# A change to a kernel

A Trainium2 kernel in raw Bass. Each change is traced through the code before it is run; then its result is given, and at the end why.

## The inputs

The reference program's inputs, by name, type and shape:

~~~text
r_bottom_output: float32 [512, 128]
ids: int32 [512, 26]
tbl_0: float32 [125000, 128]
tbl_1: float32 [1000, 128]
tbl_2: float32 [1000, 128]
tbl_3: float32 [12500, 128]
tbl_4: float32 [1000, 128]
tbl_5: float32 [1000, 128]
tbl_6: float32 [12500, 128]
tbl_7: float32 [1250, 128]
tbl_8: float32 [12500, 128]
tbl_9: float32 [12500, 128]
tbl_10: float32 [12500, 128]
tbl_11: float32 [1000, 128]
tbl_12: float32 [1250, 128]
tbl_13: float32 [1000, 128]
tbl_14: float32 [1000, 128]
tbl_15: float32 [12500, 128]
tbl_16: float32 [1000, 128]
tbl_17: float32 [12500, 128]
tbl_18: float32 [1250, 128]
tbl_19: float32 [12500, 128]
tbl_20: float32 [12500, 128]
tbl_21: float32 [1250, 128]
tbl_22: float32 [1000, 128]
tbl_23: float32 [1000, 128]
tbl_24: float32 [1000, 128]
tbl_25: float32 [1000, 128]
W_top1: float32 [479, 512]
b_top1: float32 [512]
W_top2: float32 [512, 256]
b_top2: float32 [256]
W_top3: float32 [256, 1]
~~~

## The kernel

This version passes the check below.

~~~python
import concourse.bass as bass
from concourse import mybir
from contextlib import ExitStack
BATCH, DIM, TABLES = 512, 128, 26
FEATURES = TABLES + 1
SLOTS = 32
TILE = 128
TILES = BATCH // TILE
HID1, HID2 = 512, 256
TURN = 4
STRIPS = 4
STRIP_ITEMS = TILE // STRIPS
BANDS = (FEATURES - 1) // 2
FIRSTS_PER_CHUNK = 9
CHUNKS = FEATURES // FIRSTS_PER_CHUNK
CHUNK_ROWS = FIRSTS_PER_CHUNK * BANDS
BIAS_ROW = CHUNK_ROWS
SMALL = [1, 2, 4, 5, 11, 13, 14, 16, 22, 23, 24, 25]
BIG = [7, 12]
BIG_COUPLES = [2]
PICKED = SMALL[:4] + BIG + SMALL[4:]
PICKS = len(PICKED)
COUPLES = PICKS // 2
GATHERED = [f for f in range(TABLES) if f not in PICKED]
ORDER = PICKED + GATHERED
SMALL_ROWS, BIG_ROWS = 1000, 1250
RPP, BIG_RPP = -(-SMALL_ROWS // 128), -(-BIG_ROWS // 128)
RAWS = 3
WARM_UP = 14
HALF = RPP // 2
FIRST_G = 1 + PICKS
TURNS = [list(range(i, min(i + TURN, FEATURES))) for i in range(FIRST_G, FEATURES, TURN)]
NT = len(TURNS)
def rpp(i):
    return BIG_RPP if i // 2 in BIG_COUPLES else RPP
def places(i):
    half = rpp(i) // 2
    return list(range(half, rpp(i))) + list(range(1, half)) + [0]
def dve_onehots(j):
    return sum((2 if k == 0 else 1) * (rpp(2 * k) - 1) for k in range(j))
def act_onehots(j):
    return sum(2 if k == 0 else 1 for k in range(j))
AFTER_PICK = {2: [(0, 0)], 3: [(0, 1)], 4: [(0, 2)], 6: [(1, 0)], 7: [(1, 1)], 8: [(1, 2)], 10: [(2, 0)], 11: [(2, 1)],
              13: [(2, 2)]}
TAIL_TURNS = [(3, 0), ("z", 0), (3, 1), ("z", 1), (3, 2), ("z", 2), ("z", 3)]
TURN_ORDER = [rows for i in range(PICKS) for rows in AFTER_PICK.get(i, [])] + TAIL_TURNS
PLACE = {what: n for n, what in enumerate(TURN_ORDER)}
BY_ACT = [n < len(TURN_ORDER) - len(TAIL_TURNS) for n in range(len(TURN_ORDER))]
COPIES = [BY_ACT[:n + 1].count(BY_ACT[n]) for n in range(len(TURN_ORDER))]
def dlrm_tower(nc, bottom_turned, ids, picked_ids, picked, tables, w1, w2, b2, w3, out):
    f32, f32r, i32 = mybir.dt.float32, mybir.dt.float32r, mybir.dt.int32
    ALU, ACT = mybir.AluOpType, mybir.ActivationFunctionType
    with ExitStack() as ctx:
        def sb(name, shape, dt=f32):
            return ctx.enter_context(nc.sbuf_tensor(name, shape, dt))
        def ps(name, shape):
            return ctx.enter_context(nc.psum_tensor(name, shape, f32))
        def sem(name):
            return ctx.enter_context(nc.semaphore(name))
        ids_all = sb("ids_all", [128, TILES, TABLES], i32)
        ids_wide = [sb(f"ids_wide{i}", [128, 2, BATCH], i32) for i in range(2)]
        row_int = sb("row_int", [128, RPP + BIG_RPP], i32)
        row_of = sb("row_of", [128, RPP + BIG_RPP])
        minus_row = sb("minus_row", [128, RPP + BIG_RPP])
        distance = sb("distance", [128, 2, BATCH])
        table_raw = [sb(f"table_raw{i}", [128, BIG_RPP, DIM]) for i in range(RAWS)]
        table_hi = [sb(f"table_hi{i}", [128, BIG_RPP, DIM], f32r) for i in range(2)]
        table_lo = [sb(f"table_lo{i}", [128, BIG_RPP, DIM], f32r) for i in range(2)]
        onehot = [sb(f"onehot{i}", [128, RPP, 2, BATCH], f32r) for i in range(2)]
        bottom_t = sb("bottom_t", [128, BATCH])
        rows = [sb(f"rows{i}", [128, FEATURES - FIRST_G, DIM]) for i in range(2)]
        features = sb("features", [128, BATCH // 2, FEATURES, 2])
        grams = sb("grams", [128, FEATURES - 1 + BANDS, SLOTS])
        bands = [sb(f"bands{i}", [128, CHUNKS, CHUNK_ROWS]) for i in range(2)]
        pairs = [sb(f"pairs{i}", [128, CHUNKS, TILE]) for i in range(2)]
        ident = sb("ident", [128, 128])
        with nc.sbuf_tensor("onehot_far", [128, BIG_RPP - RPP, 2, BATCH], f32r) as onehot_far:
            pass
        w1_sb = sb("w1_sb", [128, CHUNKS + 1, HID1])
        w2_sb = sb("w2_sb", [128, HID1 // 128, HID2])
        b2_sb = sb("b2_sb", [128, HID2 // 128])
        w3_sb = sb("w3_sb", [128, HID2 // 128])
        h1 = sb("h1", [128, HID1 // 128, TILE])
        h2 = sb("h2", [128, HID2 // 128, TILE])
        y_sb = distance[0:1, 0, :]
        turn_ps = [ps(f"turn_ps{i}", [128, TURN, TILE]) for i in range(2)]
        prod_ps = [ps(f"prod_ps{i}", [128, STRIP_ITEMS, SLOTS]) for i in range(2)]
        mlp_ps = [ps(f"mlp_ps{i}", [128, 4, TILE]) for i in range(2)]
        pick_ps = mlp_ps
        def first_row(i):
            return RPP if rpp(i) > RPP else 0
        def onehot_of(i, c):
            if c < RPP:
                return onehot[i // 2 % 2][:, c, :, :]
            return onehot_far[:, c - RPP, :, :]
        ids_in = sem("ids_in")
        first_wide_in = sem("first_wide_in")
        wide_in = [sem(f"wide_in{i}") for i in range(2)]
        first_half_in = sem("first_half_in")
        first_hi_ready = sem("first_hi_ready")
        first_lo_ready = sem("first_lo_ready")
        table_in = [sem(f"table_in{i}") for i in range(RAWS)]
        bottom_in = sem("bottom_in")
        w1_in = sem("w1_in")
        mlp_in = sem("mlp_in")
        rows_in = [[sem(f"rows_in{i}_{g}") for g in range(NT)] for i in range(2)]
        ident_zero = sem("ident_zero")
        ident_ready = sem("ident_ready")
        row_int_ready = sem("row_int_ready")
        row_of_ready = sem("row_of_ready")
        minus_row_ready = sem("minus_row_ready")
        distance_ready = sem("distance_ready")
        onehot_act = sem("onehot_act")
        hi_ready = sem("hi_ready")
        lo_ready = sem("lo_ready")
        onehot_ready = sem("onehot_ready")
        picked_done = sem("picked_done")
        picks_ready = sem("picks_ready")
        fills_ready = sem("fills_ready")
        warm_ready = sem("warm_ready")
        bottom_ready = sem("bottom_ready")
        turned = sem("turned")
        turn_dve = sem("turn_dve")
        turn_act = sem("turn_act")
        prods_done = sem("prods_done")
        grams_ready = sem("grams_ready")
        bands_ready = sem("bands_ready")
        h1_done = sem("h1_done")
        h1_ready = sem("h1_ready")
        h2_done = sem("h2_done")
        h2_ready = sem("h2_ready")
        y_done = sem("y_done")
        y_ready = sem("y_ready")
        out_done = sem("out_done")
        block = ctx.enter_context(nc.Block())
        @block.sync
        def _(sp):
            sp.dma_start(ids_all[:], ids).then_inc(ids_in, 16)
            sp.dma_start(table_raw[0][:, HALF:RPP, :], picked[0][:, HALF:RPP, :]).then_inc(first_half_in, 16)
            sp.dma_start(table_raw[0][:, 0:HALF, :], picked[0][:, 0:HALF, :]).then_inc(table_in[0], 16)
            sp.dma_start(ids_wide[0][:, 1, :], picked_ids[0][1].partition_broadcast(128)).then_inc(wide_in[0], 16)
            for i in range(1, PICKS):
                if i % 2 == 1 and i + 1 < PICKS:
                    j = (i + 1) // 2
                    if j >= 2:
                        sp.wait_ge(onehot_ready, dve_onehots(j - 1))
                        sp.wait_ge(distance_ready, act_onehots(j - 1))
                    sp.dma_start(ids_wide[j % 2][:], picked_ids[j].partition_broadcast(128)).then_inc(wide_in[j % 2], 16)
                if i >= RAWS:
                    sp.wait_ge(lo_ready, i - RAWS + 1)
                    sp.wait_ge(hi_ready, i - RAWS + 1)
                sp.dma_start(table_raw[i % RAWS][:, 0:rpp(i), :], picked[i]).then_inc(table_in[i % RAWS], 16)
                if i == 2:
                    sp.dma_start(bottom_t[:], bottom_turned).then_inc(bottom_in, 16)
            sp.wait_ge(picked_done, 2 * BIG_COUPLES[-1] + 2)
            for c in range(CHUNKS + 1):
                sp.dma_start(w1_sb[:, c, :], w1[128 * c:128 * c + 128, :]).then_inc(w1_in, 16)
            sp.dma_start(w2_sb[:], w2.rearrange("(c p) n -> p c n", p=128)).then_inc(mlp_in, 16)
            sp.dma_start(b2_sb[:], b2).then_inc(mlp_in, 16)
            sp.dma_start(w3_sb[:], w3).then_inc(mlp_in, 16)
            sp.wait_ge(y_ready, TILES)
            sp.dma_start(out.rearrange("b n -> n b"), y_sb).then_inc(out_done, 16)
            sp.wait_ge(out_done, 16)
        @block.gpsimd
        def _(pool):
            nc.gpsimd.iota(row_int[:, 0:RPP], pattern=[[1, RPP]], base=0, channel_multiplier=RPP
                           ).then_inc(row_int_ready, 1)
            nc.gpsimd.iota(row_int[:, RPP:], pattern=[[1, BIG_RPP]], base=0, channel_multiplier=BIG_RPP
                           ).then_inc(row_int_ready, 1)
            nc.gpsimd.memset(ident[:], 0.0).then_inc(ident_zero, 1)
            pool.wait_ge(ident_zero, 1)
            nc.gpsimd.affine_select(out=ident[:], in_=ident[:], compare_op=ALU.not_equal, fill=1.0, base=0,
                                    pattern=[[-1, 128]], channel_multiplier=1).then_inc(ident_ready, 1)
            pool.wait_ge(ids_in, 16)
            for t in range(TILES):
                for g, turn in enumerate(TURNS):
                    if t >= 2:
                        pool.wait_ge(turned, PLACE[(t - 2, g)] + 1)
                    for slot in turn:
                        table = ORDER[slot - 1]
                        nc.gpsimd.indirect_dma_start(
                            out=rows[t % 2][:, slot - FIRST_G, :], out_offset=None, in_=tables[table],
                            in_offset=bass.IndirectOffsetOnAxis(ap=ids_all[:, t, table:table + 1], axis=0),
                        ).then_inc(rows_in[t % 2][g], 16)
        def copy_turned(engine_copy, n):
            what, part = TURN_ORDER[n]
            if what == "z":
                return engine_copy(pairs[part % 2][0:CHUNK_ROWS, :, :], turn_ps[n % 2][0:CHUNK_ROWS, 0:CHUNKS, :])
            slots = TURNS[part]
            dst = features[:, bass.ts(what, TILE // 2), slots[0]:slots[-1] + 1, :].rearrange("p b f i -> p f b i")
            return engine_copy(dst, turn_ps[n % 2][:, 0:len(slots), :].rearrange("p f (b i) -> p f b i", i=2))
        @block.vector
        def _(dve):
            def low_half(i, begin, end):
                return nc.vector.tensor_tensor(table_lo[i % 2][:, begin:end, :], table_raw[i % RAWS][:, begin:end, :],
                                               table_hi[i % 2][:, begin:end, :].bitcast(f32), ALU.subtract)
            def pick_operands(i):
                j = i // 2
                if i == 0:
                    dve.wait_ge(first_wide_in, 16)
                elif i == 1 or i % 2 == 0:
                    dve.wait_ge(wide_in[j % 2], 16 * (j // 2 + 1))
                if i % 2 == 0 and j >= 2:
                    dve.wait_ge(picked_done, 2 * (j - 1))
                for c in places(i)[:-1]:
                    row = row_of[:, first_row(i) + c:first_row(i) + c + 1]
                    if j == 0:
                        nc.vector.tensor_scalar(onehot[0][:, c, i, :], ids_wide[0][:, i, :], row,
                                                None, ALU.is_equal).then_inc(onehot_ready, 1)
                    elif i % 2 == 0:
                        nc.vector.tensor_scalar(onehot_of(i, c), ids_wide[j % 2][:], row,
                                                None, ALU.is_equal).then_inc(onehot_ready, 1)
                if i == 0:
                    dve.wait_ge(first_half_in, 16)
                    dve.wait_ge(first_hi_ready, 1)
                    low_half(0, HALF, RPP).then_inc(first_lo_ready, 1)
                dve.wait_ge(table_in[i % RAWS], 16 * (i // RAWS + 1))
                dve.wait_ge(hi_ready, i + 1)
                if i >= 2:
                    dve.wait_ge(picked_done, i - 1)
                low_half(i, 0, HALF if i == 0 else rpp(i)).then_inc(lo_ready, 1)
            def turn_out(n):
                dve.wait_ge(turned, n + 1)
                copy_turned(nc.vector.tensor_copy, n).then_inc(turn_dve, 1)
            def grams_out(t):
                dve.wait_ge(prods_done, t + 1)
                by_second = prod_ps[t % 2][:].rearrange("p m c -> p c m")
                if t >= 1:
                    dve.wait_ge(bands_ready, 2 * t)
                nc.vector.transpose(grams[:, 0:FEATURES - 1, :], by_second[:, 1:FEATURES, :]
                                    ).then_inc(grams_ready, 1)
                nc.vector.transpose(grams[:, FEATURES - 1:, :], by_second[:, 0:BANDS, :]
                                    ).then_inc(grams_ready, 1)
            nc.vector.memset(h1[:, 0, :], 0.0).then_inc(warm_ready, 1)
            dve.wait_ge(row_int_ready, 2)
            nc.vector.tensor_copy(row_of[:], row_int[:]).then_inc(row_of_ready, 1)
            for i in range(2):
                nc.vector.memset(pairs[i][96:128, :, :], 1.0).then_inc(fills_ready, 1)
                nc.vector.memset(prod_ps[i][:], 0.0).then_inc(fills_ready, 1)
            dve.wait_ge(row_of_ready, 1)
            for i in range(PICKS):
                pick_operands(i)
            dve.wait_ge(fills_ready, 4)
            grams_out(0)
            turn_out(PLACE[(3, 0)])
            turn_out(PLACE[("z", 0)])
            grams_out(1)
            turn_out(PLACE[(3, 1)])
            turn_out(PLACE[("z", 1)])
            grams_out(2)
            turn_out(PLACE[(3, 2)])
            turn_out(PLACE[("z", 2)])
            grams_out(3)
            turn_out(PLACE[("z", 3)])
        @block.scalar
        def _(act):
            def table_high(i):
                j = i // 2
                minus = minus_row[:, first_row(i):first_row(i) + 1]
                if i == 0:
                    act.wait_ge(first_wide_in, 16)
                elif i == 1 or i % 2 == 0:
                    act.wait_ge(wide_in[j % 2], 16 * (j // 2 + 1))
                if i % 2 == 0 and j >= 1:
                    act.wait_ge(onehot_act, act_onehots(j))
                if j == 0:
                    nc.scalar.activation(distance[:, i, :], ids_wide[0][:, i, :], ACT.Abs, bias=minus
                                         ).then_inc(distance_ready, 1)
                elif i % 2 == 0:
                    nc.scalar.activation(distance[:], ids_wide[j % 2][:], ACT.Abs, bias=minus
                                         ).then_inc(distance_ready, 1)
                if i == 0:
                    act.wait_ge(first_half_in, 16)
                    nc.scalar.copy(table_hi[0][:, HALF:RPP, :], table_raw[0][:, HALF:RPP, :]
                                   ).then_inc(first_hi_ready, 1)
                act.wait_ge(table_in[i % RAWS], 16 * (i // RAWS + 1))
                if i >= 2:
                    act.wait_ge(picked_done, i - 1)
                end = HALF if i == 0 else rpp(i)
                nc.scalar.copy(table_hi[i % 2][:, 0:end, :], table_raw[i % RAWS][:, 0:end, :]).then_inc(hi_ready, 1)
                if j == 0:
                    act.wait_ge(distance_ready, i + 1)
                    nc.scalar.activation(onehot[0][:, 0, i, :], distance[:, i, :], ACT.Relu, bias=1.0, scale=-4.0
                                         ).then_inc(onehot_act, 1)
                elif i % 2 == 0:
                    act.wait_ge(distance_ready, act_onehots(j + 1))
                    if j >= 2:
                        act.wait_ge(picked_done, 2 * (j - 1))
                    nc.scalar.activation(onehot[j % 2][:, 0, :, :], distance[:], ACT.Relu, bias=1.0, scale=-4.0
                                         ).then_inc(onehot_act, 1)
            def pick_out(i):
                act.wait_ge(picked_done, i + 1)
                nc.scalar.copy(features[:, :, 1 + i, :],
                               pick_ps[i % 2][:].rearrange("p a (b i) -> p (a b) i", i=2)
                               ).then_inc(picks_ready, 1)
            def turn_out(n):
                act.wait_ge(turned, n + 1)
                copy_turned(nc.scalar.copy, n).then_inc(turn_act, 1)
            def bands_out(t):
                gram = grams[:]
                for half, (begin, end) in enumerate(((0, 1), (1, CHUNKS))):
                    act.wait_ge(grams_ready, 2 * t + half + 1)
                    band = bass.AP(gram.tensor, gram.offset + (SLOTS + 1) * FIRSTS_PER_CHUNK * begin,
                                   [gram.ap[0], [SLOTS + 1, FIRSTS_PER_CHUNK * (end - begin)], [SLOTS, BANDS]])
                    nc.scalar.copy(bands[t % 2][:, begin:end, :].rearrange("p q (f d) -> p (q f) d", d=BANDS), band
                                   ).then_inc(bands_ready, 1)
            def h1_out(t, bank):
                act.wait_ge(h1_done, 2 * t + bank + 1)
                nc.scalar.activation(h1[:, 2 * bank:2 * bank + 2, :], mlp_ps[bank][:, 0:2, :], ACT.Relu
                                     ).then_inc(h1_ready, 1)
            def h2_out(t, bank):
                act.wait_ge(h2_done, 2 * t + bank + 1)
                nc.scalar.activation(h2[:, bank, :], mlp_ps[bank][:, 2, :], ACT.Relu, bias=b2_sb[:, bank:bank + 1]
                                     ).then_inc(h2_ready, 1)
            def y_out(t):
                act.wait_ge(y_done, t + 1)
                nc.scalar.copy(y_sb[:, bass.ts(t, TILE)], mlp_ps[0][0:1, 3, :]).then_inc(y_ready, 1)
            act.dma_start(ids_wide[0][:, 0, :], picked_ids[0][0].partition_broadcast(128)).then_inc(first_wide_in, 16)
            act.wait_ge(row_int_ready, 2)
            nc.scalar.activation(minus_row[:], row_int[:], ACT.Copy, scale=-1.0).then_inc(minus_row_ready, 1)
            act.wait_ge(minus_row_ready, 1)
            for i in range(PICKS + 2):
                if i < PICKS:
                    table_high(i)
                if i == 3:
                    act.wait_ge(bottom_in, 16)
                    nc.scalar.copy(features[:, :, 0, :], bottom_t[:].rearrange("p (b i) -> p b i", i=2)).then_inc(bottom_ready, 1)
                for rows_of in AFTER_PICK.get(i - 2, []):
                    turn_out(PLACE[rows_of])
                if 1 <= i <= PICKS:
                    pick_out(i - 1)
            act.wait_ge(fills_ready, 4)
            act.wait_ge(mlp_in, 48)
            act.wait_ge(onehot_act, act_onehots(COUPLES))
            bands_out(0)
            bands_out(1)
            h1_out(0, 0)
            h1_out(0, 1)
            h2_out(0, 0)
            h2_out(0, 1)
            y_out(0)
            bands_out(2)
            h1_out(1, 0)
            h1_out(1, 1)
            h2_out(1, 0)
            h2_out(1, 1)
            y_out(1)
            bands_out(3)
            h1_out(2, 0)
            h1_out(2, 1)
            h2_out(2, 0)
            h2_out(2, 1)
            y_out(2)
            h1_out(3, 0)
            h1_out(3, 1)
            h2_out(3, 0)
            h2_out(3, 1)
            y_out(3)
        @block.tensor
        def _(pe):
            def pick(i):
                if i == 0:
                    pe.wait_ge(first_hi_ready, 1)
                else:
                    pe.wait_ge(hi_ready, i + 1)
                if i >= 2:
                    pe.wait_ge(picks_ready, i - 1)
                acc = pick_ps[i % 2][:].rearrange("p a b -> p (a b)")
                for n, c in enumerate(places(i)):
                    if i == 0 and n == HALF:
                        pe.wait_ge(hi_ready, 1)
                    before = dve_onehots(i // 2) + (RPP - 1 if i == 1 else 0)
                    if c == 0:
                        pe.wait_ge(onehot_act, i + 1 if i < 2 else act_onehots(i // 2 + 1))
                    elif i % 2 == 0 or i == 1:
                        pe.wait_ge(onehot_ready, before + n + 1)
                    nc.tensor.matmul(acc, table_hi[i % 2][:, c, :], onehot_of(i, c)[:, i % 2, :],
                                     start=(n == 0), stop=False)
                if i == 0:
                    pe.wait_ge(first_lo_ready, 1)
                else:
                    pe.wait_ge(lo_ready, i + 1)
                for n, c in enumerate(places(i)):
                    if i == 0 and n == HALF:
                        pe.wait_ge(lo_ready, 1)
                    last = nc.tensor.matmul(acc, table_lo[i % 2][:, c, :], onehot_of(i, c)[:, i % 2, :],
                                            start=False, stop=(n == rpp(i) - 1))
                last.then_inc(picked_done, 1)
            def copied(n):
                pe.wait_ge(turn_act if BY_ACT[n] else turn_dve, COPIES[n])
            def turn_bank_free(n):
                if n >= 2:
                    copied(n - 2)
            def turn(t, g):
                n = PLACE[(t, g)]
                pe.wait_ge(rows_in[t % 2][g], 16 * len(TURNS[g]) * (t // 2 + 1))
                turn_bank_free(n)
                for i, slot in enumerate(TURNS[g]):
                    last = nc.tensor.transpose(turn_ps[n % 2][:, i, :], rows[t % 2][:, slot - FIRST_G, :], ident[:])
                last.then_inc(turned, 1)
            def products(t, half):
                if half == 0:
                    for g in range(NT):
                        copied(PLACE[(t, g)])
                    if t >= 2:
                        pe.wait_ge(grams_ready, 2 * (t - 1))
                for m in range(STRIP_ITEMS // 2 * half, STRIP_ITEMS // 2 * (half + 1)):
                    for s in range(STRIPS):
                        b = TILE * t + STRIP_ITEMS * s + m
                        item = features[:, b // 2, :, b % 2]
                        last = nc.tensor.matmul(prod_ps[t % 2][32 * s:32 * s + FEATURES, m, 0:FEATURES],
                                                item, item, start=True, stop=True)
                if half == 1:
                    last.then_inc(prods_done, 1)
            def pairs_turn(t):
                n = PLACE[("z", t)]
                turn_bank_free(n)
                for q in range(CHUNKS):
                    if q < 2:
                        pe.wait_ge(bands_ready, 2 * t + q + 1)
                    last = nc.tensor.transpose(turn_ps[n % 2][0:CHUNK_ROWS, q, :], bands[t % 2][:, q, :], ident[:])
                last.then_inc(turned, 1)
            def layer1_units(t, n, c, start, stop):
                rhs = bottom_t[:, bass.ts(t, TILE)] if c == CHUNKS else pairs[t % 2][:, c, :]
                return nc.tensor.matmul(mlp_ps[n // 2][:, n % 2, :], w1_sb[:, c, 128 * n:128 * n + 128], rhs,
                                        start=start, stop=stop, skip_group_check=True)
            def layer1(t):
                for n in (2, 3, 0, 1):
                    if n == 0 and t >= 1:
                        pe.wait_ge(y_ready, t)
                    layer1_units(t, n, CHUNKS, n % 2 == 0, False)
                copied(PLACE[("z", t)])
                for n in range(4):
                    for c in range(CHUNKS):
                        last = layer1_units(t, n, c, False, c == CHUNKS - 1)
                    if n % 2 == 1:
                        last.then_inc(h1_done, 1)
            def layer2(t):
                for m in range(2):
                    for c in range(4):
                        if m == 0 and c % 2 == 0:
                            pe.wait_ge(h1_ready, 2 * t + c // 2 + 1)
                        last = nc.tensor.matmul(mlp_ps[m][:, 2, :], w2_sb[:, c, 128 * m:128 * m + 128], h1[:, c, :],
                                                start=(c == 0), stop=(c == 3))
                    last.then_inc(h2_done, 1)
            def layer3(t):
                for m in range(2):
                    pe.wait_ge(h2_ready, 2 * t + m + 1)
                    last = nc.tensor.matmul(mlp_ps[0][0:1, 3, :], w3_sb[:, m:m + 1], h2[:, m, :],
                                            start=(m == 0), stop=(m == 1))
                last.then_inc(y_done, 1)
            pe.wait_ge(warm_ready, 1)
            for _ in range(WARM_UP):
                nc.tensor.matmul(turn_ps[0][:, 0, :], h1[:, 0, :], h1[:, 0, :], start=True, stop=True)
            for i in range(PICKS):
                pick(i)
                for rows_of in AFTER_PICK.get(i, []):
                    if rows_of == (0, 0):
                        pe.wait_ge(ident_ready, 1)
                    turn(*rows_of)
            pe.wait_ge(fills_ready, 4)
            pe.wait_ge(bottom_ready, 1)
            pe.wait_ge(picks_ready, PICKS)
            products(0, 0)
            products(0, 1)
            turn(3, 0)
            products(1, 0)
            pairs_turn(0)
            products(1, 1)
            turn(3, 1)
            pe.wait_ge(w1_in, 16 * (CHUNKS + 1))
            pe.wait_ge(mlp_in, 48)
            layer1(0)
            products(2, 0)
            pairs_turn(1)
            layer2(0)
            layer3(0)
            products(2, 1)
            turn(3, 2)
            layer1(1)
            products(3, 0)
            pairs_turn(2)
            layer2(1)
            layer3(1)
            products(3, 1)
            layer1(2)
            pairs_turn(3)
            layer2(2)
            layer3(2)
            layer1(3)
            layer2(3)
            layer3(3)
_GATHERED = [f"tbl_{f}" for f in GATHERED]
def kernel(**inputs):
    import numpy as _np
    import concourse.bacc as _bacc
    from concourse import mybir as _mybir
    from concourse.bass_utils import run_bass_kernel_spmd as _run
    arrays = {n: _np.ascontiguousarray(inputs[n]) for n in ["W_top2"] + _GATHERED}
    arrays["bottom_turned"] = _np.ascontiguousarray(_np.asarray(inputs["r_bottom_output"]).T)
    for n in ("b_top2", "W_top3"):
        arrays[n] = _np.ascontiguousarray(_np.asarray(inputs[n]).reshape(HID2 // 128, 128).T)
    ids = _np.asarray(inputs["ids"])
    arrays["picked_ids"] = _np.ascontiguousarray(ids[:, PICKED].T).reshape(COUPLES, 2, BATCH)
    small = _np.zeros((len(SMALL), 128 * RPP, DIM), _np.float32)
    for i, f in enumerate(SMALL):
        small[i, :SMALL_ROWS] = _np.asarray(inputs[f"tbl_{f}"])
    arrays["picked_small"] = small.reshape(len(SMALL), 128, RPP, DIM)
    big = _np.zeros((len(BIG), 128 * BIG_RPP, DIM), _np.float32)
    for i, f in enumerate(BIG):
        big[i, :BIG_ROWS] = _np.asarray(inputs[f"tbl_{f}"])
    arrays["picked_big"] = big.reshape(len(BIG), 128, BIG_RPP, DIM)
    arrays["ids"] = _np.ascontiguousarray(ids.reshape(TILES, TILE, TABLES).transpose(1, 0, 2))
    w = _np.asarray(inputs["W_top1"])
    w1 = _np.zeros(((CHUNKS + 1) * 128, HID1), w.dtype)
    pair_row = _np.zeros((FEATURES, FEATURES), _np.int64)
    first, second = _np.triu_indices(FEATURES, k=1)
    pair_row[first, second] = pair_row[second, first] = _np.arange(len(first))
    feature = _np.array([0] + [1 + f for f in ORDER])
    one = _np.repeat(_np.arange(FEATURES), BANDS)
    other = (one + 1 + _np.tile(_np.arange(BANDS), FEATURES)) % FEATURES
    for q in range(CHUNKS):
        part = slice(CHUNK_ROWS * q, CHUNK_ROWS * (q + 1))
        w1[128 * q:128 * q + CHUNK_ROWS] = w[pair_row[feature[one[part]], feature[other[part]]]]
    w1[BIAS_ROW] = _np.asarray(inputs["b_top1"])
    w1[128 * CHUNKS:] = w[len(first):]
    arrays["W_top1"] = w1
    nc = _bacc.Bacc("TRN2", target_bir_lowering=False, num_devices=1)
    ap = {n: nc.dram_tensor(f"in_{n}_dram", a.shape, _mybir.dt.from_np(a.dtype), kind="ExternalInput").ap()
          for n, a in arrays.items()}
    out = nc.dram_tensor("out_0_dram", (BATCH, 1), _mybir.dt.float32, kind="ExternalOutput").ap()
    dlrm_tower(nc, ap["bottom_turned"], ap["ids"], ap["picked_ids"],
               [ap["picked_big"][BIG.index(f)] if f in BIG else ap["picked_small"][SMALL.index(f)] for f in PICKED],
               {f: ap[f"tbl_{f}"] for f in GATHERED}, ap["W_top1"], ap["W_top2"],
               ap["b_top2"], ap["W_top3"], out)
    r = _run(nc, [{f"in_{n}_dram": a for n, a in arrays.items()}], core_ids=[0])
    return r.results[0]["out_0_dram"]
~~~

## The check

Each version is built for the chip and then run in the instruction-level simulator with its race detector on. The run must end, and the outputs must be finite and agree with the reference within bounds. A version can fail by a data race, a semaphore race, a deadlock, NaN or inf, wrong values, a read of memory that it has not written, or a refusal by the build. The simulator fills memory that was never written with NaN and refuses most reads of bytes that still belong to an earlier tile. The race detector takes semaphore waits and drains, with what follows from them, as order. Queue order serves between TensorE's matmuls and transposes, except in the row-tile case below; on another engine it does not order a compute instruction's write after an earlier compute instruction's read, whatever the distance. It also counts as data races, when nothing orders them, two engines on one PSUM bank and 32-partition quadrant, reads included; two matmuls from different row tiles of one tiling mode into one bank and quadrant; and two Pool instructions in which different Q7 cores both read or both write the same 16 partitions, the cores being counted from each operand's start partition. A wait on an engine's compute instruction covers its earlier compute instructions. Most reads of SBUF or PSUM bytes last written under another tensor's name are refused, padding included.

## Change 1, to the kernel above

~~~diff
--- before.py
+++ after.py
@@ -20,26 +20,39 @@
 BIG_COUPLES = [2]
 PICKED = SMALL[:4] + BIG + SMALL[4:]
 PICKS = len(PICKED)
-COUPLES = PICKS // 2
+WHOLE = PICKS - 2
+PARTS = [(i, 0, 2) for i in range(WHOLE)] + [(WHOLE, 0, 1), (WHOLE + 1, 0, 1), (WHOLE, 1, 2), (WHOLE + 1, 1, 2)]
+SIDE = 256
+COUPLES = -(-PICKS // 2)
 GATHERED = [f for f in range(TABLES) if f not in PICKED]
 ORDER = PICKED + GATHERED
 SMALL_ROWS, BIG_ROWS = 1000, 1250
 RPP, BIG_RPP = -(-SMALL_ROWS // 128), -(-BIG_ROWS // 128)
 RAWS = 3
 WARM_UP = 14
+NARROW = (0, 1)
+ACT_SHARE = {}
 HALF = RPP // 2
 FIRST_G = 1 + PICKS
 TURNS = [list(range(i, min(i + TURN, FEATURES))) for i in range(FIRST_G, FEATURES, TURN)]
 NT = len(TURNS)
 def rpp(i):
     return BIG_RPP if i // 2 in BIG_COUPLES else RPP
+def leads(i):
+    return i in NARROW or i % 2 == 0
 def places(i):
     half = rpp(i) // 2
     return list(range(half, rpp(i))) + list(range(1, half)) + [0]
-def dve_onehots(j):
-    return sum((2 if k == 0 else 1) * (rpp(2 * k) - 1) for k in range(j))
-def act_onehots(j):
-    return sum(2 if k == 0 else 1 for k in range(j))
+def act_chunks(i):
+    return places(i)[rpp(i) - ACT_SHARE.get(i, 1):]
+def dve_chunks(i):
+    return places(i)[:rpp(i) - ACT_SHARE.get(i, 1)]
+def dve_onehots(i):
+    return sum(len(dve_chunks(k)) for k in range(i) if leads(k))
+def act_onehots(i):
+    return sum(len(act_chunks(k)) for k in range(i) if leads(k))
+def leader(i):
+    return i if leads(i) else i - 1
 AFTER_PICK = {2: [(0, 0)], 3: [(0, 1)], 4: [(0, 2)], 6: [(1, 0)], 7: [(1, 1)], 8: [(1, 2)], 10: [(2, 0)], 11: [(2, 1)],
               13: [(2, 2)]}
 TAIL_TURNS = [(3, 0), ("z", 0), (3, 1), ("z", 1), (3, 2), ("z", 2), ("z", 3)]
@@ -89,10 +102,18 @@
         pick_ps = mlp_ps
         def first_row(i):
             return RPP if rpp(i) > RPP else 0
-        def onehot_of(i, c):
+        def compared(i, c):
+            if i in NARROW:
+                return onehot[i // 2 % 2][:, c % RPP, i % 2 + c // RPP, :]
             if c < RPP:
                 return onehot[i // 2 % 2][:, c, :, :]
             return onehot_far[:, c - RPP, :, :]
+        def onehot_of(i, c):
+            return compared(i, c) if i in NARROW else compared(i, c)[:, i % 2, :]
+        def ids_of(i):
+            return ids_wide[i // 2 % 2][:, i % 2, :] if i in NARROW else ids_wide[i // 2 % 2][:]
+        def distance_of(i):
+            return distance[:, i % 2, :] if i in NARROW else distance[:]
         ids_in = sem("ids_in")
         first_wide_in = sem("first_wide_in")
         wide_in = [sem(f"wide_in{i}") for i in range(2)]
@@ -135,17 +156,21 @@
         block = ctx.enter_context(nc.Block())
         @block.sync
         def _(sp):
+            def wide_ids(j):
+                tables_of = min(2, PICKS - 2 * j)
+                sp.dma_start(ids_wide[j % 2][:, 0:tables_of, :], picked_ids[2 * j:2 * j + tables_of].partition_broadcast(128)
+                             ).then_inc(wide_in[j % 2], 16)
             sp.dma_start(ids_all[:], ids).then_inc(ids_in, 16)
             sp.dma_start(table_raw[0][:, HALF:RPP, :], picked[0][:, HALF:RPP, :]).then_inc(first_half_in, 16)
             sp.dma_start(table_raw[0][:, 0:HALF, :], picked[0][:, 0:HALF, :]).then_inc(table_in[0], 16)
-            sp.dma_start(ids_wide[0][:, 1, :], picked_ids[0][1].partition_broadcast(128)).then_inc(wide_in[0], 16)
+            sp.dma_start(ids_wide[0][:, 1, :], picked_ids[1].partition_broadcast(128)).then_inc(wide_in[0], 16)
             for i in range(1, PICKS):
                 if i % 2 == 1 and i + 1 < PICKS:
                     j = (i + 1) // 2
                     if j >= 2:
-                        sp.wait_ge(onehot_ready, dve_onehots(j - 1))
-                        sp.wait_ge(distance_ready, act_onehots(j - 1))
-                    sp.dma_start(ids_wide[j % 2][:], picked_ids[j].partition_broadcast(128)).then_inc(wide_in[j % 2], 16)
+                        sp.wait_ge(onehot_ready, dve_onehots(2 * j - 2))
+                        sp.wait_ge(distance_ready, act_onehots(2 * j - 2))
+                    wide_ids(j)
                 if i >= RAWS:
                     sp.wait_ge(lo_ready, i - RAWS + 1)
                     sp.wait_ge(hi_ready, i - RAWS + 1)
@@ -198,17 +223,13 @@
                 j = i // 2
                 if i == 0:
                     dve.wait_ge(first_wide_in, 16)
-                elif i == 1 or i % 2 == 0:
+                elif leads(i):
                     dve.wait_ge(wide_in[j % 2], 16 * (j // 2 + 1))
                 if i % 2 == 0 and j >= 2:
                     dve.wait_ge(picked_done, 2 * (j - 1))
-                for c in places(i)[:-1]:
-                    row = row_of[:, first_row(i) + c:first_row(i) + c + 1]
-                    if j == 0:
-                        nc.vector.tensor_scalar(onehot[0][:, c, i, :], ids_wide[0][:, i, :], row,
-                                                None, ALU.is_equal).then_inc(onehot_ready, 1)
-                    elif i % 2 == 0:
-                        nc.vector.tensor_scalar(onehot_of(i, c), ids_wide[j % 2][:], row,
+                if leads(i):
+                    for c in dve_chunks(i):
+                        nc.vector.tensor_scalar(compared(i, c), ids_of(i), row_of[:, first_row(i) + c:first_row(i) + c + 1],
                                                 None, ALU.is_equal).then_inc(onehot_ready, 1)
                 if i == 0:
                     dve.wait_ge(first_half_in, 16)
@@ -254,21 +275,25 @@
             turn_out(PLACE[("z", 3)])
         @block.scalar
         def _(act):
+            def ids_distance(i, n):
+                j = i // 2
+                if n == 0:
+                    if i == 0:
+                        act.wait_ge(first_wide_in, 16)
+                    else:
+                        act.wait_ge(wide_in[j % 2], 16 * (j // 2 + 1))
+                if i >= 2 or n >= 1:
+                    act.wait_ge(onehot_act, act_onehots(i) + n)
+                row = first_row(i) + act_chunks(i)[n]
+                nc.scalar.activation(distance_of(i), ids_of(i), ACT.Abs, bias=minus_row[:, row:row + 1]
+                                     ).then_inc(distance_ready, 1)
+            def near_onehots(i, n):
+                act.wait_ge(distance_ready, act_onehots(i) + n + 1)
+                if n == 0 and i >= 4:
+                    act.wait_ge(picked_done, 2 * (i // 2 - 1))
+                nc.scalar.activation(compared(i, act_chunks(i)[n]), distance_of(i), ACT.Relu, bias=1.0, scale=-4.0
+                                     ).then_inc(onehot_act, 1)
             def table_high(i):
-                j = i // 2
-                minus = minus_row[:, first_row(i):first_row(i) + 1]
-                if i == 0:
-                    act.wait_ge(first_wide_in, 16)
-                elif i == 1 or i % 2 == 0:
-                    act.wait_ge(wide_in[j % 2], 16 * (j // 2 + 1))
-                if i % 2 == 0 and j >= 1:
-                    act.wait_ge(onehot_act, act_onehots(j))
-                if j == 0:
-                    nc.scalar.activation(distance[:, i, :], ids_wide[0][:, i, :], ACT.Abs, bias=minus
-                                         ).then_inc(distance_ready, 1)
-                elif i % 2 == 0:
-                    nc.scalar.activation(distance[:], ids_wide[j % 2][:], ACT.Abs, bias=minus
-                                         ).then_inc(distance_ready, 1)
                 if i == 0:
                     act.wait_ge(first_half_in, 16)
                     nc.scalar.copy(table_hi[0][:, HALF:RPP, :], table_raw[0][:, HALF:RPP, :]
@@ -278,20 +303,20 @@
                     act.wait_ge(picked_done, i - 1)
                 end = HALF if i == 0 else rpp(i)
                 nc.scalar.copy(table_hi[i % 2][:, 0:end, :], table_raw[i % RAWS][:, 0:end, :]).then_inc(hi_ready, 1)
-                if j == 0:
-                    act.wait_ge(distance_ready, i + 1)
-                    nc.scalar.activation(onehot[0][:, 0, i, :], distance[:, i, :], ACT.Relu, bias=1.0, scale=-4.0
-                                         ).then_inc(onehot_act, 1)
-                elif i % 2 == 0:
-                    act.wait_ge(distance_ready, act_onehots(j + 1))
-                    if j >= 2:
-                        act.wait_ge(picked_done, 2 * (j - 1))
-                    nc.scalar.activation(onehot[j % 2][:, 0, :, :], distance[:], ACT.Relu, bias=1.0, scale=-4.0
-                                         ).then_inc(onehot_act, 1)
-            def pick_out(i):
-                act.wait_ge(picked_done, i + 1)
-                nc.scalar.copy(features[:, :, 1 + i, :],
-                               pick_ps[i % 2][:].rearrange("p a (b i) -> p (a b) i", i=2)
+            def operands(i):
+                if leads(i):
+                    ids_distance(i, 0)
+                table_high(i)
+                if leads(i):
+                    near_onehots(i, 0)
+                    for n in range(1, len(act_chunks(i))):
+                        ids_distance(i, n)
+                        near_onehots(i, n)
+            def pick_out(part):
+                i, begin, end = PARTS[part]
+                act.wait_ge(picked_done, part + 1)
+                nc.scalar.copy(features[:, SIDE // 2 * begin:SIDE // 2 * end, 1 + i, :],
+                               pick_ps[i % 2][:, 2 * begin:2 * end, :].rearrange("p a (b i) -> p (a b) i", i=2)
                                ).then_inc(picks_ready, 1)
             def turn_out(n):
                 act.wait_ge(turned, n + 1)
@@ -315,24 +340,31 @@
             def y_out(t):
                 act.wait_ge(y_done, t + 1)
                 nc.scalar.copy(y_sb[:, bass.ts(t, TILE)], mlp_ps[0][0:1, 3, :]).then_inc(y_ready, 1)
-            act.dma_start(ids_wide[0][:, 0, :], picked_ids[0][0].partition_broadcast(128)).then_inc(first_wide_in, 16)
+            act.dma_start(ids_wide[0][:, 0, :], picked_ids[0].partition_broadcast(128)).then_inc(first_wide_in, 16)
             act.wait_ge(row_int_ready, 2)
             nc.scalar.activation(minus_row[:], row_int[:], ACT.Copy, scale=-1.0).then_inc(minus_row_ready, 1)
             act.wait_ge(minus_row_ready, 1)
-            for i in range(PICKS + 2):
-                if i < PICKS:
-                    table_high(i)
+            for i in range(WHOLE + 1):
+                operands(i)
                 if i == 3:
                     act.wait_ge(bottom_in, 16)
                     nc.scalar.copy(features[:, :, 0, :], bottom_t[:].rearrange("p (b i) -> p b i", i=2)).then_inc(bottom_ready, 1)
                 for rows_of in AFTER_PICK.get(i - 2, []):
                     turn_out(PLACE[rows_of])
-                if 1 <= i <= PICKS:
+                if 1 <= i < WHOLE:
                     pick_out(i - 1)
+            operands(PICKS - 1)
+            pick_out(WHOLE - 1)
+            for rows_of in AFTER_PICK.get(WHOLE - 1, []):
+                turn_out(PLACE[rows_of])
+            pick_out(WHOLE)
+            pick_out(WHOLE + 1)
+            pick_out(WHOLE + 2)
             act.wait_ge(fills_ready, 4)
             act.wait_ge(mlp_in, 48)
-            act.wait_ge(onehot_act, act_onehots(COUPLES))
+            act.wait_ge(onehot_act, act_onehots(PICKS))
             bands_out(0)
+            pick_out(WHOLE + 3)
             bands_out(1)
             h1_out(0, 0)
             h1_out(0, 1)
@@ -358,33 +390,36 @@
             y_out(3)
         @block.tensor
         def _(pe):
-            def pick(i):
+            def acc(i, begin, end):
+                return pick_ps[i % 2][:, 2 * begin:2 * end, :].rearrange("p a b -> p (a b)")
+            def pick_high(part):
+                i, begin, end = PARTS[part]
                 if i == 0:
                     pe.wait_ge(first_hi_ready, 1)
-                else:
+                elif begin == 0:
                     pe.wait_ge(hi_ready, i + 1)
-                if i >= 2:
+                if i >= 2 and begin == 0:
                     pe.wait_ge(picks_ready, i - 1)
-                acc = pick_ps[i % 2][:].rearrange("p a b -> p (a b)")
                 for n, c in enumerate(places(i)):
                     if i == 0 and n == HALF:
                         pe.wait_ge(hi_ready, 1)
-                    before = dve_onehots(i // 2) + (RPP - 1 if i == 1 else 0)
-                    if c == 0:
-                        pe.wait_ge(onehot_act, i + 1 if i < 2 else act_onehots(i // 2 + 1))
-                    elif i % 2 == 0 or i == 1:
-                        pe.wait_ge(onehot_ready, before + n + 1)
-                    nc.tensor.matmul(acc, table_hi[i % 2][:, c, :], onehot_of(i, c)[:, i % 2, :],
-                                     start=(n == 0), stop=False)
+                    if begin == 0 and leads(i) and c in dve_chunks(i):
+                        pe.wait_ge(onehot_ready, dve_onehots(i) + n + 1)
+                    elif begin == 0 and leads(i):
+                        pe.wait_ge(onehot_act, act_onehots(i) + act_chunks(i).index(c) + 1)
+                    nc.tensor.matmul(acc(i, begin, end), table_hi[i % 2][:, c, :], onehot_of(i, c)[:, SIDE * begin:SIDE * end],
+                                     start=(n == 0), stop=False, skip_group_check=True)
+            def pick_low(part):
+                i, begin, end = PARTS[part]
                 if i == 0:
                     pe.wait_ge(first_lo_ready, 1)
-                else:
+                elif begin == 0:
                     pe.wait_ge(lo_ready, i + 1)
                 for n, c in enumerate(places(i)):
                     if i == 0 and n == HALF:
                         pe.wait_ge(lo_ready, 1)
-                    last = nc.tensor.matmul(acc, table_lo[i % 2][:, c, :], onehot_of(i, c)[:, i % 2, :],
-                                            start=False, stop=(n == rpp(i) - 1))
+                    last = nc.tensor.matmul(acc(i, begin, end), table_lo[i % 2][:, c, :], onehot_of(i, c)[:, SIDE * begin:SIDE * end],
+                                            start=False, stop=(n == rpp(i) - 1), skip_group_check=True)
                 last.then_inc(picked_done, 1)
             def copied(n):
                 pe.wait_ge(turn_act if BY_ACT[n] else turn_dve, COPIES[n])
@@ -452,24 +487,34 @@
             pe.wait_ge(warm_ready, 1)
             for _ in range(WARM_UP):
                 nc.tensor.matmul(turn_ps[0][:, 0, :], h1[:, 0, :], h1[:, 0, :], start=True, stop=True)
-            for i in range(PICKS):
-                pick(i)
+            for i in range(WHOLE):
+                pick_high(i)
+                pick_low(i)
                 for rows_of in AFTER_PICK.get(i, []):
                     if rows_of == (0, 0):
                         pe.wait_ge(ident_ready, 1)
                     turn(*rows_of)
+            pick_high(WHOLE)
+            pick_low(WHOLE)
+            pick_high(WHOLE + 1)
+            pick_low(WHOLE + 1)
+            pick_high(WHOLE + 2)
             pe.wait_ge(fills_ready, 4)
             pe.wait_ge(bottom_ready, 1)
-            pe.wait_ge(picks_ready, PICKS)
+            pe.wait_ge(picks_ready, WHOLE + 2)
             products(0, 0)
+            pick_low(WHOLE + 2)
             products(0, 1)
+            pick_high(WHOLE + 3)
             turn(3, 0)
             products(1, 0)
+            pick_low(WHOLE + 3)
             pairs_turn(0)
             products(1, 1)
             turn(3, 1)
             pe.wait_ge(w1_in, 16 * (CHUNKS + 1))
             pe.wait_ge(mlp_in, 48)
+            pe.wait_ge(picks_ready, WHOLE + 4)
             layer1(0)
             products(2, 0)
             pairs_turn(1)
@@ -501,7 +546,7 @@
     for n in ("b_top2", "W_top3"):
         arrays[n] = _np.ascontiguousarray(_np.asarray(inputs[n]).reshape(HID2 // 128, 128).T)
     ids = _np.asarray(inputs["ids"])
-    arrays["picked_ids"] = _np.ascontiguousarray(ids[:, PICKED].T).reshape(COUPLES, 2, BATCH)
+    arrays["picked_ids"] = _np.ascontiguousarray(ids[:, PICKED].T)
     small = _np.zeros((len(SMALL), 128 * RPP, DIM), _np.float32)
     for i, f in enumerate(SMALL):
         small[i, :SMALL_ROWS] = _np.asarray(inputs[f"tbl_{f}"])
~~~

### Trace

1. The diff, hunk by hunk.
- Constants: `PICKS` = 14, `WHOLE` = 12. `PARTS[0..11]` are whole picks, then 12 = (12,0,1), 13 = (13,0,1), 14 = (12,1,2), 15 = (13,1,2). `SIDE` = 256. `dve_onehots` and `act_onehots` now count by pick. `AFTER_PICK` is unchanged.
- Views `compared`, `onehot_of`, `ids_of`, `distance_of` on `onehot`, `onehot_far`, `ids_wide`, `distance`.
- SP: `wide_ids`, flat `picked_ids`, waits on `onehot_ready` and `distance_ready` with `2 * j - 2`.
- DVE: `pick_operands` uses `leads` and `dve_chunks`.
- ACT: `table_high` is split into `ids_distance`, `near_onehots`, `operands`. `pick_out` copies a part of `pick_ps` into `features`.
- ACT order: the loop is `range(WHOLE + 1)`, then a hand-written tail; `picks_ready` goes to 16.
- PE: `pick_high` and `pick_low` write a column range of `pick_ps[i % 2]`; several waits need `begin == 0`.
- PE order: the loop is `range(WHOLE)`; parts 12 and 13 follow it, and parts 14 and 15 are interleaved with `products`.
- Host: `picked_ids` has shape [14, 512].

2. Do the new counts match the old ones? The leaders are 0, 1, 2, 4, 6, 8, 10, 12. `ACT_SHARE` is empty, so `act_chunks(i)` = [0] and DVE keeps `rpp(i) - 1` chunks: 7, or 9 for pick 4. For j = 2, `dve_onehots(2)` = 14 and `act_onehots(2)` = 2; the old functions at 1 gave 14 and 2. For j = 4, `dve_onehots(6)` = 7+7+7+9 = 30, old 14+7+9 = 30. For j = 6, `dve_onehots(10)` = 44 and `act_onehots(10)` = 6. The last wait, `act_onehots(PICKS)` = 8, equals the eight increments of `onehot_act`. The counts agree.

3. Do the views address the same bytes? For i in `NARROW`, c < 8, so `compared` is `onehot[0][:, c, i, :]`. For i = 4, c = 8 and 9 go to `onehot_far`, written by DVE under that name before PE's `onehot_ready` wait. `picked_ids[2 * j:2 * j + 2]` is [2, 512], broadcast into `ids_wide[j % 2][:, 0:2, :]`. No buffer grows.

4. Which waits left with the old blocks? Odd picks from 3 on no longer wait on `onehot_act` at c == 0. Pick 3 reads `onehot[1][:, 0, 1, :]`, written by `near_onehots(2, 0)`. Pick 2 already waited `onehot_act >= act_onehots(2) + 1` = 3 earlier in PE's stream, which covers it. The overwrite of `distance` keeps `act.wait_ge(onehot_act, act_onehots(i) + n)` for i >= 2; pick 1 writes only `distance[:, 1, :]`, which pick 0 does not touch. `near_onehots` keeps `picked_done >= 2 * (i // 2 - 1)`: 2 at i = 4, 10 at i = 12. These are closed.

5. Does ACT's tail let PE reach part 13? The loop issues `pick_out(0)` to `pick_out(10)`, so `picks_ready` is 11 after trip i = 11. `pick_high(12)` waits `picks_ready >= 11` and `hi_ready >= 13`, given by `operands(12)`. `operands(13)` waits `picked_done >= 12`, from part 11, which needs only `picks_ready >= 10`. `pick_out(11)` then raises `picks_ready` to 12, the value `pick_high(13)` waits for. `turn_out` of (2,0) and (2,1), places 6 and 7, follow PE's turns after picks 10 and 11. Both streams run through `pick_low(13)`.

6. Is bank `mlp_ps[0]` free when part 14 starts? `mlp_ps[0]` is [128, 4, 128] fp32, 2048 bytes per partition, one bank. Part 12 writes `[:, 0:2, :]`, columns 0 to 255, and raises `picked_done` to 13. `pick_out(12)` waits `picked_done >= 13` and reads those columns on all 128 partitions. `pick_high(14)` writes `[:, 2:4, :]`, columns 256 to 511 of the same bank, on all partitions. With `begin == 1` and i = 12 every wait in `pick_high` is skipped, including `if i >= 2 and begin == 0: pe.wait_ge(picks_ready, i - 1)`.

What PE has waited on by then: `picks_ready >= 12`, which is `pick_out(11)` on bank 1; `hi_ready >= 14`, from `operands(13)`, which precedes `pick_out(11)`; `lo_ready >= 14`, from DVE, which waited only on `table_in`, `hi_ready >= 14` and `picked_done >= 12`. None comes after `pick_out(12)`, whose increment makes `picks_ready` 13. The covering wait `pe.wait_ge(picks_ready, WHOLE + 2)` stands after `pick_high(WHOLE + 2)`. In the other direction, `picked_done >= 13` does not cover part 14's matmuls. The Trainium skill, PSUM — Partial Sum Buffer, states that two engines on one bank and quadrant collide even at disjoint columns. ScalarE's read and TensorE's eight writes are unordered on bank `mlp_ps[0]`: a data race by the check's rule.

7. Does `start=True` of part 14 spoil part 12's sums? By the same PSUM page, the first matmul of a group clears the written-bits of the bank, not the data. Part 12's group is finished in PE order, and its columns keep their values. Between `pick_high(14)` and `pick_low(14)` only `products(0, 0)` runs, into `prod_ps[0]`, so the open group's bits survive.

8. Part 15 on bank 1: `pick_high(15)` comes after `picks_ready >= 14`, which covers `pick_out(13)`. `pick_out(14)` waits `picked_done >= 15`, `pick_out(15)` waits 16, and `layer1(0)` is behind `picks_ready >= 16`. `products(0)` and `products(1)` read items 0 to 255, `features[:, 0:128]`, the half written by parts 12 and 13; parts 14 and 15 write `[:, 128:256]`. This part is ordered.

9. Who issues turn (2,2)? `AFTER_PICK[13]` = [(2, 2)], place 8, `BY_ACT[8]` true, `COPIES[8]` = 9. PE's loop now ends at i = 11 and the tail has no `turn(2, 2)`. ACT looks up keys up to 10 in the loop and 11 in the tail, so `turn_act` stops at 8. `turn(3, 0)`, n = 9, needs `copied(7)`, `turn_act >= 8`, and passes; `turned` becomes 9. DVE's `turn_out(9)` waits `turned >= 10`. `pairs_turn(0)`, n = 10, calls `copied(8)` and waits `turn_act >= 9`, which no instruction ever gives. PE stops there and DVE with it: a certain hang, after `pick_low(15)`.

10. Weighing. Two faults stand. The hang of step 9 occurs on every schedule, at `pairs_turn(0)`. The missing order of step 6 is also independent of schedule, since no chain of waits links the two accesses, and both execute before PE can pass `picks_ready >= 14`, well ahead of `pairs_turn(0)`. The printed lines do not show a build-time search for unmet waits in raw Bass, so the run is expected to start. The forecast is that the race detector reports `pick_high(14)` against `pick_out(12)` on `mlp_ps[0]` first, with the deadlock as the failure next in line.

Verdict before the run: it fails with a data race (chance of passing: 1 in 100).

### Result

The version failed with a data race.

~~~text
PsumBankConflict: PSUM bank conflict (core 0): Activation READ(mlp_ps0) and the earlier PE WRITE(mlp_ps0) both use PSUM bank 6, partitions 0-31, and nothing orders them: the earlier instruction is PE instruction #281 and engine Activation is only synchronized with PE instructions through #262.
Prior Instruction I-1053 :  PE Matmult out=[dt.float32@mlp_ps0_set+256:[[512, 128], [1, 256]]] in=[dt.float32r@onehot0_set+6400:[[8192, 128], [1, 256]], dt.float32r@table_hi0_set+768:[[1280, 128], [1, 128]]] start_tensor_calc=False stop_tensor_calc=False tile_size=(128, 128) tile_position=(0, 0) 
Current Instruction I-581 : ACT TensorCopy wait:S[picked_done]>=13 out=[dt.float32@features_set+26:[[13824, 128], [54, 128], [1, 2]]] in=[dt.float32@mlp_ps0_set:[[512, 128], [1, 256]]]  update:S[picks_ready]++1
~~~

## Trying a fix

Step 6: I-1053, PE's part 14 on columns 256 to 511, meets I-581, `pick_out(12)`, in PSUM bank 6; Activation is synchronized through #262, not #281. Each part needs its bank's previous copy. Step 9: turn (2, 2) needs issuing and copying, after part 13, keeping place 8.

~~~diff
--- before.py
+++ after.py
@@ -360,4 +360,5 @@
             pick_out(WHOLE)
             pick_out(WHOLE + 1)
+            turn_out(PLACE[(2, 2)])
             pick_out(WHOLE + 2)
             act.wait_ge(fills_ready, 4)
@@ -399,6 +400,6 @@
                 elif begin == 0:
                     pe.wait_ge(hi_ready, i + 1)
-                if i >= 2 and begin == 0:
-                    pe.wait_ge(picks_ready, i - 1)
+                if part >= 2:
+                    pe.wait_ge(picks_ready, part - 1)
                 for n, c in enumerate(places(i)):
                     if i == 0 and n == HALF:
@@ -499,4 +500,5 @@
             pick_high(WHOLE + 1)
             pick_low(WHOLE + 1)
+            turn(2, 2)
             pick_high(WHOLE + 2)
             pe.wait_ge(fills_ready, 4)
~~~

Part 14 now waits for `picks_ready` 13 and part 15 for 14, both given without later PE work. `turn(2, 2)` needs `turn_act` 7, given in trip 12, and its copy raises `turn_act` to 9 for `pairs_turn(0)`. The remaining risk is a fault hidden in the interleaved tail, such as `pick_out(15)` beside DVE's strided writes into `features`; those bytes are disjoint, so a pass is likely. Chance of passing: 90 in 100.

The patched version passed the check.

The pass confirms both edits together. The patched version was not run on a chip. No run tested either edit alone, so the hang was never shown by a run. The patch cures the race: part 14 gives up its overlap with `pick_out(12)`, which bank 6 cannot allow. Part 15's wait for 14 adds nothing after `picks_ready >= WHOLE + 2`. Part 14 now also follows `turn(2, 2)` and its gathered rows.

## Why change 1 failed

The rule is in the check and in the Trainium skill, PSUM — Partial Sum Buffer: two engines on one bank and quadrant need an order, even at disjoint columns. In the first kernel every pick from 2 on waited `picks_ready >= i - 1`, after the previous read of its bank.

For the second fault, a wait for a count needs every increment it counts to be issued; in the first kernel the loops of PE and ACT both reached key 13.

On a chip (not run) an overlap would, by that page, raise `PSUM_COLLISION` and can corrupt ScalarE's read.

The trace in hindsight. Step 6 decided it: it named `pick_out(12)` against `pick_high(14)` on `mlp_ps[0]`. Step 5 holds, and so do the counts 14, 30, 44, 6 and 8 of step 2 on recount. The result bears out step 10's forecast: the build did not refuse the unmet `turn_act >= 9`, and the race was reported first. The hang of step 9 was not reached. It follows from the code, and the patched version issues and copies turn (2,2) in both tails.

To carry over. When one PSUM bank is split into column ranges that TensorE fills and another engine drains in turns, check that waits, or what follows from them, order each TensorE write against every access of the other engine to that bank in the same 32-partition quadrant, not only to its own columns. When a loop is shortened, check that every table key it used to reach is still issued.
